# A change to a kernel

A Trainium2 kernel in raw Bass. Each change is traced through the code before it is run; then its result is given, and at the end why.

## The inputs

From the reference program:

~~~python
kernel_name = 'mk_decoder_preln_d2_seqx_r8_70d41b'
~~~

The reference program's inputs, by name, type and shape:

~~~text
x: float32 [64, 128, 128]
ctx_1024: float32 [64, 77, 128]
mask_BxS2_ik0: int32 [64, 77]
L0_attn_w_qkv: float32 [384, 128]
L0_attn_b_qkv: float32 [384]
L0_attn_w_out: float32 [128, 128]
L0_attn_b_out: float32 [128]
L0_xattn_ln_g: float32 [128]
L0_xattn_ln_b: float32 [128]
L0_xattn_Wq: float32 [128, 1024]
L0_xattn_Wkv: float32 [128, 2048]
L0_xattn_Wm: float32 [128, 1024]
L0_xattn_Wo: float32 [1024, 128]
L0_xattn_bo: float32 [128]
L0_ffn_router_w: float32 [8, 128]
L0_ffn_w1: float32 [8, 128, 512]
L0_ffn_b1: float32 [8, 512]
L0_ffn_w2: float32 [8, 512, 128]
L0_ffn_b2: float32 [8, 128]
L1_attn_W1: float32 [128, 512]
L1_attn_b1: float32 [512]
L1_attn_W2: float32 [128, 128]
L1_attn_b2: float32 [128]
L1_attn_gamma: float32 [128]
L1_attn_beta: float32 [128]
L1_xattn_Wq: float32 [128, 128]
L1_xattn_bq: float32 [128]
L1_xattn_Wk: float32 [128, 128]
L1_xattn_bk: float32 [128]
L1_xattn_Wv: float32 [128, 128]
L1_xattn_bv: float32 [128]
L1_xattn_Wo: float32 [128, 128]
L1_xattn_bo: float32 [128]
L1_ffn_w_gate: float32 [352, 128]
L1_ffn_w_up: float32 [352, 128]
L1_ffn_w_down: float32 [128, 352]
~~~

## The kernel

This version passes the check below. Parts that the changes do not touch are left out, as marked.

~~~python
from contextlib import ExitStack
import numpy as np
import concourse.bass as bass
from concourse import mybir
F32 = mybir.dt.float32
BF16 = mybir.dt.bfloat16
I32 = mybir.dt.int32
U32 = mybir.dt.uint32
ALU = mybir.AluOpType
ACT = mybir.ActivationFunctionType
AX = mybir.AxisListType
B, S, D = 64, 128, 128
# ... lines 13 to 18 left out
E, FF = 8, 512
CAP = -(-3 * B * S // (2 * E))
# ... lines 21 to 25 left out
def due(value):
    return not isinstance(value, int) or value > 0
def inside(b):
    return not isinstance(b, int) or 0 <= b < B
# ... lines 30 to 45 left out
def over_sequences(eng, step, n=B, head=2, tail=2):
    for b in range(head):
        step(b, b % 2, False)
    with eng.Fori(head // 2, (n - tail) // 2) as j:
# ... lines 50 to 53 left out
def over_sequences_and_ends(eng, step, before, after, head=2, tail=6):
    for b in range(-before, head):
        step(b, b % 2)
    with eng.Fori(head // 2, (B - tail) // 2) as j:
# ... lines 58 to 61 left out
def over_fours(eng, step, n, head, tail):
    for b in range(head):
        step(b, b % 4)
    with eng.Fori(head // 4, (n - tail) // 4) as j:
# ... lines 66 to 119 left out
def stage_causal_attention(nc, X, w, consts, tiles, later, rest, rest_loaded):
    with ExitStack() as ctx:
# ... lines 122 to 152 left out
        with nc.Block() as block:
# ... lines 154 to 192 left out
                def transposes(b, g):
                    pe.wait_ge(pn_made, 4 * b + g + 1)
                    if g == 0 and due(b):
                        pe.wait_ge(prT_act, 3 * b)
                    if g == 1 and due(b):
                        pe.wait_ge(prT_dve, b)
                    if g > 1:
                        pe.wait_ge(prT_act, 3 * b + g - 1)
                    for u in range(NU):
                        last = pe.transpose(tr[:, g % 2, 128 * u:128 * u + 128], pn[:, g, u], consts.ident[:])
                    last.then_inc(tr_made, 1)
# ... lines 204 to 247 left out
            def _(dve):
# ... lines 249 to 304 left out
                def step(b, p, last):
# ... lines 306 to 328 left out
                    if isinstance(b, int) and b == 1:
# ... lines 330 to 356 left out
            def _(act):
                def copy_xT(b):
                    if due(b):
                        act.wait_ge(proj_made, b)
                    if due(b):
                        act.wait_ge(v_made, b)
                    act.wait_ge(xT_made, b + 1)
                    act.activation(xT[:], p_xT, ACT.Copy).then_inc(xT_copied, 1)
# ... lines 365 to 379 left out
                def step(b, p, last):
# ... lines 381 to 383 left out
                    if inside(b + 2):
                        copy_xT(b + 2)
                    copy_probs(b, p, 1)
                    copy_probs(b, p, 2)
                copy_xT(0)
                copy_xT(1)
# ... lines 390 to 428 left out
def memory_attention_weights(mem, w):
# ... lines 430 to 436 left out
    rwT = mem.sbuf("rwT", [128, E])
    tri = mem.sbuf("tri", [128, 128])
    rank = mem.sbuf("rank", [128, E])
    base = mem.sbuf("base", [128, E])
# ... lines 441 to 449 left out
def stage_memory_attention(nc, X, w, consts, tiles):
    KN = S + CK
    NJ = 4
    with ExitStack() as ctx:
# ... lines 454 to 464 left out
        minus = mem.sbuf("minus", [128, 2, E])
        least = mem.sbuf("least", [128, 2])
        hit = mem.sbuf("hit", [128, 2, E])
# ... lines 468 to 471 left out
        one_hot = mem.sbuf("one_hot", [128, 2, E], BF16)
        both = mem.sbuf("both", [128, E])
        earlier = mem.sbuf("earlier", [128, E], BF16)
        place = mem.sbuf("place", [128, 2, E])
        chosen_base = mem.sbuf("chosen_base", [128, 2, E])
# ... lines 477 to 535 left out
        with nc.Block() as block:
            @block.sync
            def _(sp):
# ... lines 539 to 546 left out
                with sp.Fori(1, B // 2) as j:
                    load(j)
            @block.tensor
            def _(pe):
# ... lines 551 to 554 left out
                def router_logits(n, dst):
                    if due(n):
                        pe.wait_ge(pj_copied, n)
                    for i in range(2):
                        last = pe.matmul(dst[:, E * i:E * i + E], rT[:, i], rwT[:], start=True, stop=True)
                    return last
                def count(s, dst):
# ... lines 562 to 565 left out
                    pe.matmul(dst[:, 0:2 * E], ones_bf[:], earlier[:].unsqueeze(1).broadcast_to([128, 2, E]), start=True,
                              stop=False)
                    pe.matmul(dst[:, E:2 * E], ones_bf[:], one_hot[:, 0], start=False, stop=False)
                    return pe.matmul(dst[:, 0:2 * E], tri_bf[:], one_hot[:].rearrange("p i e -> p (i e)"), start=False,
                                     stop=True)
                def project(b, p, k):
# ... lines 572 to 588 left out
                    elif kind == "mk":
# ... lines 590 to 592 left out
                    elif kind == "v":
                        last = pe.matmul(dst, xT[:], wv[:, c], start=True, stop=True)
                    elif kind == "rT":
                        last = transpose_choice(b - 3 + c, c, dst)
                    elif kind == "lg":
                        last = router_logits(n, dst)
                    elif kind == "place":
                        last = count(b - 5, dst)
                    elif kind == "mv":
# ... lines 602 to 621 left out
                def transposes(b, j, i):
                    m = 2 * (NJ * b + j) + i
                    pe.wait_ge(normed, m + 1)
                    if due(m):
                        pe.wait_ge(prT_made, m)
                    for h in range(2):
                        for t in range(2):
                            o = 256 * h + 128 * t
                            last = pe.transpose(tr[:, o:o + 128], pn[:, j % 2, 2 * i + h, 128 * t:128 * t + 128],
                                                consts.ident[:])
                    last.then_inc(tr_made, 1)
# ... lines 633 to 654 left out
                def step(b, p, _):
                    first, last = isinstance(b, int) and b == 0, isinstance(b, int) and b == B - 1
                    for j in range(NJ):
# ... lines 658 to 661 left out
                        elif j == 1:
# ... lines 663 to 665 left out
                        elif not first:
# ... lines 667 to 669 left out
                        elif not last:
# ... lines 671 to 680 left out
                def after(i):
# ... lines 682 to 686 left out
                    elif i in (1, 5):
# ... lines 688 to 700 left out
            def _(dve):
# ... lines 702 to 750 left out
                def choose_best(s):
                    n = 4 * s
                    per_token = lambda t: t[:].unsqueeze(2).broadcast_to([128, 2, E])
                    per_expert = lambda t: t[:].unsqueeze(1).broadcast_to([128, 2, E])
# ... lines 755 to 763 left out
                def choose(s):
                    n = 4 * s
                    per_token = lambda t: t[:].unsqueeze(2).broadcast_to([128, 2, E])
                    per_expert = lambda t: t[:].unsqueeze(1).broadcast_to([128, 2, E])
# ... lines 768 to 800 left out
                def between_copies(b, p, j):
                    last = isinstance(b, int) and b == B - 1
                    ahead = not isinstance(b, int) or b + 2 < B
                    from_step = lambda n: not isinstance(b, int) or b >= n
# ... lines 805 to 832 left out
                def step(b, p, _):
                    last = isinstance(b, int) and b == B - 1
                    ahead = not isinstance(b, int) or b + 2 < B
                    for j in range(NJ):
# ... lines 837 to 853 left out
                        elif not last:
# ... lines 855 to 901 left out
            def _(act):
                def copy_route(kind, c, src, b):
                    if kind == "rT":
                        return act.activation(rT[:, c], src[:, 0:128], ACT.Copy, scale=-1.0)
                    src = src[:, 0:2 * E].rearrange("p (i e) -> p i e", i=2)
# ... lines 907 to 923 left out
                def copy_projection(b, p, k):
# ... lines 925 to 940 left out
                    elif kind == "q":
                        op = act.activation(q[:, p, 4 * c:4 * c + 4], src.rearrange("p (i q) -> p i q", i=4), ACT.Copy,
                                            scale=-XD ** -0.5)
                    elif kind == "k":
                        op = act.activation(kT[:, p, 4 * c:4 * c + 4, 0:S], src.rearrange("p (i q) -> p i q", i=4),
                                            ACT.Copy)
                    elif kind == "mk":
                        op = act.activation(ck[:, 2 * c:2 * c + 2].rearrange("p i r k -> p (i r k)"),
                                            src[:, 0:4 * CK], ACT.Copy)
                    elif kind in ("rT", "lg", "place"):
                        op = copy_route(kind, c, src, b)
                    elif kind == "v":
# ... lines 953 to 973 left out
                def step(b, p, _):
                    last = isinstance(b, int) and b == B - 1
                    routed = not isinstance(b, int) or b >= 3
                    for j in range(NJ):
# ... lines 978 to 984 left out
                        elif j == 1:
# ... lines 986 to 990 left out
                        elif not (isinstance(b, int) and b == 0):
# ... lines 992 to 1010 left out
            def _(pool):
# ... lines 1012 to 1030 left out
                def add_bias(b):
                    pool.wait_ge(ln.xn_done, b + 1)
                    pool.tensor_tensor(X[:, b], X[:, b], bo[:], ALU.add).then_inc(bo_added, 1)
                def route_norm(b, p):
                    pool.wait_ge(r_moments, b + 1)
                    pool.tensor_tensor(r_var[:, p:p + 1], r_mv[:, p, 1:2], consts.eps[:, 0:1], ALU.add)\
                        .then_inc(r_eps_added, 1)
                    pool.wait_ge(r_eps_added, b + 1)
                    if due(b - 1):
                        pool.wait_ge(XN_done, b - 1)
                    pool.tensor_tensor(r_rstd[:, p:p + 1], r_var[:, p:p + 1], consts.minus_half[:, 0:1], ALU.pow)\
                        .then_inc(r_rstd_done, 1)
                def scatter(src, h):
                    for i in range(2):
                        n = 2 * h + i
                        pool.indirect_dma_start(out=buf, out_offset=bass.IndirectOffsetOnAxis(ap=put[:, n:n + 1], axis=0),
                                                in_=src[:, i], in_offset=None, bounds_check=E * CAP - 1,
                                                oob_is_err=False).then_inc(scattered, 16)
                def keep(s):
                    pool.wait_ge(XN_done, s + 2)
                    if due(s):
                        pool.wait_ge(scattered, 16 * s)
                    for i in range(2):
                        pool.tensor_tensor(kept_XN[:, i], XN[:, i], ones[:], ALU.mult).then_inc(XN_kept, 1)
                def step(b, p, _):
                    from_step = lambda n: p == 0 and (not isinstance(b, int) or b >= n)
                    if from_step(6):
                        pool.wait_ge(placing, 3 * b - 12)
                        pool.wait_ge(XN_kept, b - 4)
                    add_bias(b)
                    if from_step(6):
                        scatter(kept_XN, 0)
                    if not isinstance(b, int) or b + 2 < B:
                        both_norms(b + 2, p)
                    if from_step(4):
                        keep(b - 4)
                    if isinstance(b, int) and b == B - 1:
                        pool.wait_ge(placing, 3 * B - 12)
                        pool.wait_ge(XN_kept, B - 4)
                        scatter(kept_XN, 0)
                    if inside(b - 1):
                        route_norm(b - 1, 1 - p)
                both_norms(0, 0)
                both_norms(1, 1)
                pool.wait_ge(buf_zeroed, 16 * rows.shape[0])
                over_sequences(pool, step, **steps)
                pool.wait_ge(placing, 3 * B - 6)
                scatter(XN[:, 0:2], 1)
                route_norm(B - 1, 1)
                pool.wait_ge(placing, 3 * B)
                scatter(XN[:, 2:4], 2)
                pool.wait_ge(scattered, 16 * B)
def no_weights(mem, w):
    return (), []
def stage_experts(nc, X, w, consts, tiles):
    T = 4
    G = CAP // (128 * T)
    buf, answers = w["scratch_x"], w["scratch_y"]
    NF = FF // 128
    with ExitStack() as ctx:
        mem = Memory(nc, ctx, "e")
        w1 = mem.sbuf("w1", [128, 2, FF])
        w2 = mem.sbuf("w2", [128, 2, NF, 128])
        b1 = mem.sbuf("b1", [128, 2, NF])
        b2 = mem.sbuf("b2", [128, 2, 128])
        xr = mem.sbuf("xr", [128, 2, T, 128])
        xT = mem.sbuf("xT", [128, 2, 512])
        hT = mem.sbuf("hT", [128, 2, NF, 512])
        yr = mem.sbuf("yr", [128, 2, T, 128])
        px = mem.psum("px", [128, 2, 512])
        ph = mem.psum("ph", [128, 4, 512])
        py = mem.psum("py", [128, 2, 512])
        w_loaded = [mem.sem("w_loaded0"), mem.sem("w_loaded1")]
        x_loaded = [mem.sem("x_loaded0"), mem.sem("x_loaded1")]
        xT_made, xT_copied = mem.sem("xT_made"), mem.sem("xT_copied")
        h_made, h_done = mem.sem("h_made"), mem.sem("h_done")
        y_made, y_done = mem.sem("y_made"), mem.sem("y_done")
        stored = [mem.sem("stored0"), mem.sem("stored1")]
        N = 2 * G
        tiles = lambda t: t.rearrange("(g t p) d -> g p t d", t=T, p=128)
# ... lines 1111 to 1118 stand in the diff
                def body(j):
                    for r in range(2):
                        e = 2 * j + r
                        if due(N * (j - 1) + G * (r + 1)):
                            sp.wait_ge(y_made, N * (j - 1) + G * (r + 1))
                        if due(N * (j - 1) + G * (r + 1)):
                            sp.wait_ge(y_done, N * (j - 1) + G * (r + 1))
                        sp.dma_start(w1[:, r], w["e_w1"][e]).then_inc(w_loaded[r], 16)
                        sp.dma_start(w2[:, r], w["e_w2"][e].rearrange("(f p) d -> p f d", p=128))\
                            .then_inc(w_loaded[r], 16)
                        sp.dma_start(b1[:, r], w["e_b1"][e]).then_inc(w_loaded[r], 16)
                        sp.dma_start(b2[:, r], w["e_b2"][e].unsqueeze(0).broadcast_to([128, D])).then_inc(w_loaded[r], 16)
                        for g in range(G):
                            k = G * r + g
                            n = N * j + k
                            if due(n - 1):
                                sp.wait_ge(xT_made, n - 1)
                            sp.dma_start(xr[:, k % 2], x_rows[n]).then_inc(x_loaded[k % 2], 16)
                            if not (isinstance(j, int) and k < 2):
                                store(n - 2, k % 2)
                def store(n, ring):
                    sp.wait_ge(y_done, n + 1)
                    sp.dma_start(y_rows[n], yr[:, ring]).then_inc(stored[ring], 16)
                over_pairs(sp, body)
                store(N * E // 2 - 2, 0)
                store(N * E // 2 - 1, 1)
                for s in stored:
                    sp.wait_ge(s, 16 * (E // 2) * G)
            @block.tensor
            def _(pe):
                def transposes(j, k):
                    n = N * j + k
                    if due(16 * (G * j + k // 2 + 1)):
                        pe.wait_ge(x_loaded[k % 2], 16 * (G * j + k // 2 + 1))
                    if due(n - 1):
                        pe.wait_ge(xT_copied, n - 1)
                    for t in range(T):
                        last = pe.transpose(px[:, k % 2, 128 * t:128 * t + 128], xr[:, k % 2, t], consts.ident[:])
                    last.then_inc(xT_made, 1)
                def up(j, k):
                    n = N * j + k
                    r = k // G
                    if k % G == 0:
                        if due(64 * (j + 1)):
                            pe.wait_ge(w_loaded[r], 64 * (j + 1))
                    pe.wait_ge(xT_copied, n + 1)
                    for f in range(NF):
                        if due(NF * (n - 1) + f + 1):
                            pe.wait_ge(h_done, NF * (n - 1) + f + 1)
                        pe.matmul(ph[:, f], w1[:, r, 128 * f:128 * f + 128], xT[:, k % 2], start=True, stop=True)\
                            .then_inc(h_made, 1)
                def down(j, k):
                    n = N * j + k
                    r = (k // G) % 2
                    if due(n - 1):
                        pe.wait_ge(y_done, n - 1)
                    pe.wait_ge(h_done, NF * n + NF)
                    for t in range(T):
                        for f in range(NF):
                            last = pe.matmul(py[:, k % 2, 128 * t:128 * t + 128], hT[:, k % 2, f, 128 * t:128 * t + 128],
                                             w2[:, r, f], start=f == 0, stop=f == NF - 1)
# ... lines 1180 to 1191 stand in the diff
            def _(act):
                def body(j):
                    for k in range(N):
                        n = N * j + k
                        r = k // G
                        if due(n - 1):
                            act.wait_ge(y_made, n - 1)
                        if k % G == 0:
                            if due(64 * (j + 1)):
                                act.wait_ge(w_loaded[r], 64 * (j + 1))
                        for f in range(NF):
                            act.wait_ge(h_made, NF * n + f + 1)
                            act.activation(hT[:, k % 2, f], ph[:, f], ACT.Gelu, bias=b1[:, r, f:f + 1])\
                                .then_inc(h_done, 1)
                over_pairs(act, body)
            @block.vector
            def _(dve):
                def copy_xT(j, k):
                    if due(NF * (N * j + k - 1)):
                        dve.wait_ge(h_made, NF * (N * j + k - 1))
                    dve.wait_ge(xT_made, N * j + k + 1)
                    dve.tensor_copy(xT[:, k % 2], px[:, k % 2]).then_inc(xT_copied, 1)
                def add_bias(j, k):
                    n = N * j + k
                    if due(16 * (G * j + k // 2)):
                        dve.wait_ge(stored[k % 2], 16 * (G * j + k // 2))
                    dve.wait_ge(y_made, n + 1)
                    dve.tensor_tensor(yr[:, k % 2], py[:, k % 2].rearrange("p (t d) -> p t d", t=T),
                                      b2[:, k // G].unsqueeze(1).broadcast_to([128, T, 128]), ALU.add)\
# ... lines 1221 to 1231 stand in the diff
    w1 = mem.sbuf("w1", [128, 4, 128])
    w2 = mem.sbuf("w2", [128, 128])
    b2 = mem.sbuf("b2", [128, 128])
    gain = mem.sbuf("gain", [128, 2])
    rows = mem.sbuf("rows", [128, 256])
    ones = mem.sbuf("ones", [128, 640])
    part = mem.sbuf("part", [128, 3])
    own = mem.sbuf("own", [128, NU])
    loads = [(w1[:].rearrange("p a b -> p (a b)"), w["d_w1"]), (w2[:], w["d_w2"]), (b2[:], bcast(w["d_b2"])),
            (gain[:], w["d_gain"]), (rows[:], w["d_rows"]), (ones[:], w["d_ones"]), (part[:], w["d_part"]),
            (own[:], w["d_own"])]
    return (w1, w2, b2, gain, rows, ones, part, own), loads
def stage_silu_attention(nc, X, w, consts, tiles):
    answers = w["scratch_y"]
    AHEAD = 5
    LEAD = 4
    with ExitStack() as ctx:
        mem = Memory(nc, ctx, "d")
        w1, w2, b2, gain, rows, ones, part, own = tiles
        parts = mem.sbuf("parts", [128, 3, 256], BF16)
        rest = mem.sbuf("rest", [128, 256])
        biases = mem.sbuf("biases", [128, 640], BF16)
        mean_of = mem.sbuf("mean_of", [128, 128])
        w2g = mem.sbuf("w2g", [128, 128])
        beta = mem.sbuf("beta", [128, 128])
        w2c = mem.sbuf("w2c", [128, 128])
        const = mem.sbuf("const", [128, 128])
        xT = mem.sbuf("xT", [128, 2, 128])
        qku = mem.sbuf("qku", [128, 4, 3, 128])
        vx = mem.sbuf("vx", [128, 4, NU, 128])
        qx = mem.sbuf("qx", [128, 2, NU, 128])
        at = mem.sbuf("at", [128, 2, NG, NU, 128])
        zT = mem.sbuf("zT", [128, 128])
        xn = mem.sbuf("xn", [128, 2, 128])
        x_stats = mem.sbuf("x_stats", [128, 2, 6])
        z_stats = mem.sbuf("z_stats", [128, 2, 6])
        mv = mem.sbuf("mean_var", [128, 2, 2, 2])
        var_eps = mem.sbuf("var_eps", [128, 2, 2])
        rstd = mem.sbuf("rstd", [128, 2, 2])
        early = mem.sbuf("early", [128, AHEAD, D])
        got = mem.sbuf("got", [128, 4, D])
        index = mem.sbuf("index", [128, 4], U32)
        sc = mem.psum("sc", [128, NG, 512])
        pq = mem.psum("pq", [128, 512])
        po = mem.psum("po", [128, 512])
        px = mem.psum("px", [128, 512])
        pz = mem.psum("pz", [128, 512])
        p_v, p_qku, p_z, p_y = pq[:, 0:128], pq[:, 128:512], pz[:, 0:128], pz[:, 128:256]
        prepared, folded = mem.sem("prepared"), mem.sem("folded")
        gain_spread, zeroed = mem.sem("gain_spread"), mem.sem("zeroed")
        early_fetched = [mem.sem(f"early_fetched{n}") for n in range(AHEAD)]
        fetched = [mem.sem(f"fetched{n}") for n in range(4)]
        index_made, combined = mem.sem("index_made"), mem.sem("combined")
        x_seen, z_seen, moments_done = mem.sem("x_seen"), mem.sem("z_seen"), mem.sem("moments_done")
        eps_added, rstd_done, xn_done = mem.sem("eps_added"), mem.sem("rstd_done"), mem.sem("xn_done")
        xT_made, xT_copied, proj_made = mem.sem("xT_made"), mem.sem("xT_copied"), mem.sem("proj_made")
        qk_acted, vx_made, qx_made = mem.sem("qk_acted"), mem.sem("vx_made"), mem.sem("qx_made")
        scored, at_made, pv_made = mem.sem("scored"), mem.sem("at_made"), mem.sem("pv_made")
        zT_made, y_made = mem.sem("zT_made"), mem.sem("y_made")
        const_added, y_added = mem.sem("const_added"), mem.sem("y_added")
        steps = dict(n=B + 2, head=4, tail=10)
        with nc.Block() as block:
            @block.tensor
            def _(pe):
                def transpose_x(b, p):
                    pe.wait_ge(xn_done, b + 1)
                    if due(b):
                        pe.wait_ge(xT_copied, b)
                    pe.transpose(px[:, 0:128], xn[:, p], consts.ident[:]).then_inc(xT_made, 1)
                def project(b, p):
                    if due(b):
                        pe.wait_ge(vx_made, b)
                    pe.matmul(pq[:], biases[:, 0:128], biases[:, 128:640], start=True, stop=False)
                    pe.wait_ge(xT_copied, b + 1)
                    pe.matmul(p_v, xT[:, p], w1[:, 1], start=False, stop=False)
                    for n, k in enumerate((2, 3, 0)):
                        last = pe.matmul(pq[:, 128 * n + 128:128 * n + 256], w1[:, k], xT[:, p], start=False, stop=n == 2)
                    last.then_inc(proj_made, 1)
                def score(b, r):
                    if due(b):
# ... lines 1312 to 1356 left out
            def _(act):
                def copy_xT(b, p):
                    if due(b - 1):
                        act.wait_ge(proj_made, b - 1)
                    act.wait_ge(xT_made, b + 1)
                    act.activation(xT[:, p], px[:, 0:128], ACT.Copy).then_inc(xT_copied, 1)
# ... lines 1363 to 1382 left out
                def step(b, r):
# ... lines 1384 to 1386 left out
                    if inside(b + 2):
                        copy_xT(b + 2, r % 2)
# ... lines 1389 to 1394 left out
                copy_xT(0, 0)
                activate(0, 0)
                spread_values(0, 0)
                copy_xT(1, 1)
# ... lines 1399 to 1506 left out
            def _(pool):
# ... lines 1508 to 1510 left out
                def fetch(b, dst, offset, sem):
                    pool.indirect_dma_start(out=dst, out_offset=None, in_=answers,
                                            in_offset=bass.IndirectOffsetOnAxis(ap=offset, axis=0),
                                            bounds_check=E * CAP - 1, oob_is_err=False).then_inc(sem, 16)
# ... lines 1515 to 1552 left out
def stage_context_attention(nc, X, w, consts, tiles):
    KP = 96
    with ExitStack() as ctx:
# ... lines 1556 to 1591 left out
        with nc.Block() as block:
# ... lines 1593 to 1633 left out
                def transposes(b, g):
                    copied = prT_dve if g % 2 else prT_act
                    pe.wait_ge(pn_made, 4 * b + g + 1)
                    if due(2 * b + g // 2):
                        pe.wait_ge(copied, 2 * b + g // 2)
                    for u in range(NU):
                        last = pe.transpose(tr[0:KP, g % 2, 128 * u:128 * u + 128], pn[:, g, u], consts.ident[:])
                    last.then_inc(tr_made, 1)
# ... lines 1642 to 1783 left out
            def _(act):
                def copy_xT(b):
                    if due(b):
                        act.wait_ge(proj_made, b)
                    act.wait_ge(xT_made, b + 1)
                    act.activation(xT[:], p_xT, ACT.Copy).then_inc(xT_copied, 1)
# ... lines 1790 to 1804 left out
                def step(b, p):
                    if inside(b - 1):
                        copy_even(b - 1, 1 - p, 0)
                    if inside(b + 1):
                        copy_xT(b + 1)
# ... lines 1810 to 1916 left out
def fp4_round(eng, f, b, p, q_read):
    if due(b):
        eng.wait_ge(f.q_done, b)
    eng.wait_ge(f.sum_done, b + 1)
    eng.tensor_tensor(f.rounded[:], f.sum[:, p], f.magic[:, p], ALU.subtract).then_inc(f.round_done, 1)
    if due(b - 1):
        eng.wait_ge(q_read, b - 1)
    eng.wait_ge(f.round_done, b + 1)
    eng.tensor_tensor(blocks(f.q[:, p]), blocks(f.rounded[:]), per_block(f.scale[:, p]), ALU.mult)\
# ... lines 1926 to 1932 left out
def stage_fp4_ffn(nc, X, w, consts, tiles):
    with ExitStack() as ctx:
# ... lines 1935 to 1947 left out
        py = mem.psum("py", [128, 512])
# ... lines 1949 to 1964 left out
        with nc.Block() as block:
# ... lines 1966 to 2014 left out
            def _(act):
# ... lines 2016 to 2021 left out
                def copy_xT(b):
                    if due(b):
                        act.wait_ge(gu_made, b)
                    act.wait_ge(xT_made, b + 1)
                    act.activation(xT[:], pm, ACT.Copy).then_inc(xT_copied, 1)
# ... lines 2027 to 2038 left out
                def step(b, p, last):
                    if inside(b + 1):
                        copy_xT(b + 1)
# ... lines 2042 to 2051 left out
                copy_xT(0)
# ... lines 2053 to 2180 left out
def build(nc, w):
    with ExitStack() as ctx:
        mem = Memory(nc, ctx, "all")
        w = w | {n: nc.dram_tensor(n, (E * CAP, D), F32, kind="Internal").ap() for n in ("scratch_x", "scratch_y")}
# ... lines 2185 to 2222 left out
def laid_out(i):
# ... lines 2224 to 2250 left out
    a["rank"] = np.arange(E, 0, -1, dtype=np.float32)
    a["base"] = (np.arange(E) * CAP - 1).astype(np.float32)
    a["e_w1"], a["e_w2"] = f(i["L0_ffn_w1"]), f(i["L0_ffn_w2"])
    a["e_b1"] = f(f(i["L0_ffn_b1"]).reshape(E, FF // 128, 128).transpose(0, 2, 1))
# ... lines 2255 to 2287 left out
~~~

## The check

Each version is built for the chip and then run in the instruction-level simulator with its race detector on. The run must end, and the outputs must be finite and agree with the reference within bounds. A version can fail by a data race, a semaphore race, a deadlock, NaN or inf, wrong values, a read of memory that it has not written, or a refusal by the build. The simulator fills memory that was never written with NaN and refuses most reads of bytes that still belong to an earlier tile.

## Change 1, to the kernel above

~~~diff
--- before.py
+++ after.py
@@ -1111,8 +1111,9 @@
         x_rows, y_rows = tiles(buf), tiles(answers)
         def over_pairs(eng, body):
             body(0)
-            with eng.Fori(1, E // 2) as j:
+            with eng.Fori(1, E // 2 - 1) as j:
                 body(j)
+            body(E // 2 - 1)
         with nc.Block() as block:
             @block.sync
             def _(sp):
@@ -1180,12 +1181,16 @@
                     last.then_inc(y_made, 1)
                 def body(j):
                     for k in range(N):
-                        transposes(j, k)
                         up(j, k)
+                        if k < N - 1:
+                            transposes(j, k + 1)
+                        elif not (isinstance(j, int) and j == E // 2 - 1):
+                            transposes(j + 1, 0)
                         if k > 0:
                             down(j, k - 1)
                         elif not (isinstance(j, int) and j == 0):
                             down(j - 1, N - 1)
+                transposes(0, 0)
                 over_pairs(pe, body)
                 down(E // 2 - 1, N - 1)
             @block.scalar
@@ -1221,11 +1226,15 @@
                         .then_inc(y_done, 1)
                 def body(j):
                     for k in range(N):
-                        copy_xT(j, k)
+                        if k < N - 1:
+                            copy_xT(j, k + 1)
+                        elif not (isinstance(j, int) and j == E // 2 - 1):
+                            copy_xT(j + 1, 0)
                         if k > 0:
                             add_bias(j, k - 1)
                         elif not (isinstance(j, int) and j == 0):
                             add_bias(j - 1, N - 1)
+                copy_xT(0, 0)
                 over_pairs(dve, body)
                 add_bias(E // 2 - 1, N - 1)
 def silu_attention_weights(mem, w):
~~~

### Trace

1. The hunks, in order.
   - `over_pairs`: the loop becomes `Fori(1, E // 2 - 1)`, followed by a Python-level `body(E // 2 - 1)`. SP, PE, ACT and DVE all take this path where they use the helper.
   - PE `body`: `up(j, k)` comes first, then the transposes of the next group, then the earlier `down`. A `transposes(0, 0)` precedes the loop. This touches px, xr, ph, xT, `x_loaded`, `xT_copied` and `xT_made`.
   - DVE `body`: `copy_xT` runs one group ahead, with `copy_xT(0, 0)` before the loop. This touches px, xT, `h_made`, `xT_made` and `xT_copied`.

2. Constants. `CAP` = 3·64·128/16 = 1536 and T = 4, so G = 1536/512 = 3 and N = 6. E // 2 = 4, so the groups are n = 0..23. The new helper runs body(0) with an int, j = 1, 2 in the Fori, and body(3) with an int. Coverage is complete: 1 + 2 + 1 = 4 bodies. The end guards `j == E // 2 - 1` therefore see a real int 3 and drop group 24 on both PE and DVE.

3. PSUM and px. Do the earlier transposes overwrite a bank still being read? `px` is [128, 2, 512] fp32, one 2 KiB bank per slot. transposes(n) waits `xT_copied` >= n - 1, so copy n - 2 from that bank has completed. While DVE copies n, PE may write n + 1 in the other bank. For n = 2 the wait is 1, which copy 0 satisfies. At the seam, transposes(j + 1, 0) with j = 2 gives n = 18 and waits for 17, meaning copy 16. The wait line closes this.

4. xT. copy n waits `h_made` >= 4(n - 1), so every matmul of up(n - 2), which read the same slot, has completed. up(n) waits `xT_copied` >= n + 1. For n = 0 there is no reader, and `due(-4)` drops the wait. Closed by those waits.

5. ph, hT and py. up(n) waits h_done 4(n - 1) + f + 1 for each f, so ACT has read ph[f] of group n - 1. ACT waits `y_made` >= n - 1 before rewriting hT's slot. down(n) waits `y_done` >= n - 1 before rewriting py's bank and `h_done` >= 4n + 4 before reading hT. None of these relies on the old position of transposes.

6. xr loading. Can transposes(n + 1) wait for a load that itself waits on something later on PE? Before load n + 1, SP passes load n, which needs `xT_made` >= n - 1, and store(n - 2), which needs `y_done` >= n - 1. down(n - 2) is issued in PE iteration n - 1, before up(n). At the expert seams, load 6j + 3 needs `y_made` and `y_done` >= 6j, and down(6j - 1) is in iteration 6j, two before the transposes in iteration 6j + 2. Load 6(j + 1) needs 6j + 3, and down(6j + 2) is in iteration 6j + 3. The reordering alone makes no cycle here. The x count is right too: transposes(3, 0) wants 16·(9 + 1) = 160 on ring 0, which are loads 0, 2, ..., 18.

7. DVE order. Iteration n does copy n + 1, then add_bias(n - 1). Copy n + 1 needs `xT_made` >= n + 2, whose transpose PE issues in iteration n after up(n). up(n) needs copy n, issued one DVE iteration earlier. There is no cycle in this pair.

8. The helper also drives SP: `over_pairs(sp, body)`. SP's body was not edited and holds `if not (isinstance(j, int) and k < 2): store(n - 2, k % 2)`. Which bodies have an int j? Before the change only j = 0 did, where n - 2 = -2 and -1 do not exist. Now j = 3 is also an int.
   - j = 3, k = 0: n = 18, and store(16, 0) is skipped.
   - j = 3, k = 1: n = 19, and store(17, 1) is skipped.
   - j = 3, k = 2: n = 20, and store(18, 0) is issued after its wait.

   The two tail calls store 22 and 23 only, so groups 16 and 17 are never stored.

9. Does a wait depend on them? DVE add_bias(3, 0) is n = 18. Its guard is due(16·9), and it executes `dve.wait_ge(stored[0], 144)`. Ring 0 stores issued by then are 0, 2, ..., 14, which are eight stores and 128. The last, store(14), is issued in body j = 2 at k = 4. The ninth was to be store(16).

10. Could another store fill the count? The next ring 0 store is store(18, 0), at k = 2 of the last body. It begins with `sp.wait_ge(y_done, 19)`. The 19th `y_done` increment is add_bias(18) itself, which is the instruction held by `stored[0]` >= 144. SP waits for DVE and DVE waits for SP.

11. Is that point reached? add_bias(17) waits `stored[1]` >= 16·(6 + 2) = 128. Ring 1 stores 1, 3, ..., 15 are eight, and store(15) is issued in j = 2, k = 5, so it passes and `y_done` becomes 18. In the last body SP passes its weight waits for r = 0 (`y_made` and `y_done` >= 15), then loads 18 and 19. Load 20 needs `xT_made` >= 19, which is transposes(18), issued in PE iteration 17. SP then stands at `y_done` >= 19. DVE does copy 20 in its iteration 19 if its inputs come, and stands at add_bias(18).

12. Could anything else increment `stored[0]`? Within this stage only `store` increments it, and SP issues in order behind its wait. Even without the cycle, the closing wait `16 * (E // 2) * G` = 192 would see 11·16 = 176 per ring.

13. Ranking. Steps 3 to 7 leave no race and no cycle from the pipelining. Steps 8 to 11 give a circular wait that holds on every schedule. The missing rows 16 and 17 of `scratch_y` would be read only by a later stage, behind the hang. The forecast is a hang in the expert stage, with SP at `y_done` >= 19 and DVE at `stored[0]` >= 144.

Verdict before the run: it deadlocks (chance of passing: 2 in 100).

### Result

The version deadlocked.

~~~text
DeadlockException: Deadlock detected!
simulate(): machine quiescent with 5 timeline(s) still parked — deadlock:
  Core 0: SP waits for DVE, DVE waits for SP.
  The program has branches, so an instruction said to be still to come may never run.
  Core 0: SP is stuck at I-7151 (DMACopy, kernel.py:1142): e_y_done (Sem118) is 18 and must be >= 19. DVE I-8292 (TensorTensor, kernel.py:1224) would add 1, but comes 1 instruction after I-8291, where DVE is stuck; 5 more instructions would add to it.
  Core 0: DVE is stuck at I-8291 (EventSemaphore, just before kernel.py:1224): e_stored0 (Sem119) is 128 and must be >= 144. SP I-7151 (DMACopy, kernel.py:1142) would add 16, but SP is stuck at it; 2 more instructions would add to it.
  Core 0: PL is stuck at I-8330 (EventSemaphore): barrier_Pool_Activation_PE_DVE_SP_gather (Sem96) is 0 and must be >= 4. SP I-8327 (Drain, just after kernel.py:1142) would add 1, but comes 16 instructions after I-7151, where SP is stuck; 127 more instructions would add to it.
  Core 0: PE is stuck at I-7758 (EventSemaphore, just before kernel.py:1157): e_x_loaded1 (Sem112) is 160 and must be >= 176. SP I-7159 (DMACopy, kernel.py:1137) would add 16, but comes 6 instructions after I-7151, where SP is stuck; 1 more instruction would add to it.
  Core 0: ACT is stuck at I-8120 (EventSemaphore, just before kernel.py:1209): e_y_made (Sem117) is 19 and must be >= 20. PE I-7780 (Matmult, kernel.py:1179) would add 1, but comes 21 instructions after I-7758, where PE is stuck; 4 more instructions would add to it.
~~~

## Trying a fix

Steps 8 to 11 found this fault: SP at 1142 sees `e_y_done` 18, needs 19; DVE before 1224 sees `e_stored0` 128, needs 144. The repair must issue `store(16, 0)` and `store(17, 1)` in the peeled body, skipping only at `j == 0`.

~~~diff
--- before.py
+++ after.py
@@ -1136,5 +1136,5 @@
                                 sp.wait_ge(xT_made, n - 1)
                             sp.dma_start(xr[:, k % 2], x_rows[n]).then_inc(x_loaded[k % 2], 16)
-                            if not (isinstance(j, int) and k < 2):
+                            if not (isinstance(j, int) and j == 0 and k < 2):
                                 store(n - 2, k % 2)
                 def store(n, ring):
~~~

The last body now stores 16 after load 18 and 17 after load 19, so ring 0 reaches 144 before add_bias(18), and each ring ends at 12 stores, the 192 of the closing wait. Store 16 needs `y_done` >= 17, which add_bias(16) supplies without a later load. A fault of the pipelined order hidden behind the hang is the remaining risk; the px, xT and load waits of steps 3 to 7 speak against it. Chance of passing: 95 in 100.

The patched version passed the check.

The pass confirms that the guard was the fault and that both stores belong in the peeled body. The patch cures it, adds no order beyond what the stores need, and keeps the lookahead and the peeled body, though no run tested either hunk alone. No other printed guard of this stage needs mending: those on PE and DVE already name the value of `j`. The patched version was not run on a chip.

## Why change 1 failed

SP's guard used "`j` is a Python int" to mean "first body". The code decides the case: the guard exists because groups -2 and -1 do not exist, and that holds at j = 0 alone. Before the change, the last pair ran inside the `Fori`, where `j` was no int, so its stores were issued.

The emitted program itself holds the circular wait, so a chip would hang as well (not run). The Trainium skill's page on debugging hangs lists unsatisfiable semaphore waits as a cause.

The trace in hindsight. The forecast was right, and by the real cause. Steps 8 to 10 decided it, and the message confirms step 11's count of 18.

One phrase is false. Step 13 says "missing rows 16 and 17 of `scratch_y`"; the index n picks groups of T·128 = 512 rows, so 8192 to 9215 are the rows missing.

Step 12's second fault, 176 against the closing 192, has the same root and is absent from the patched version, which issues 12 stores per ring.

The failing run stopped in the last body, so it alone does not settle the pipelining of steps 3 to 7. The patched version keeps that pipelining and passes in the simulator. Step 13's remark on who reads `scratch_y` rests partly on left-out lines; the cause does not.

To carry over. When a loop iteration is peeled into a Python-level call, check every `isinstance(j, int)` guard in each body that the loop runs, on every engine and the unedited ones included, and recount the increments those guards leave out.
